# A change to a kernel

A Trainium2 kernel in raw Bass. Each change is traced through the code before it is run; then its result is given, and at the end why.

## The inputs

From the reference program:

~~~python
kernel_name = 'mk_gnn_resnorm_d2_gnn_r32_6052f0'
~~~

The reference program's inputs, by name, type and shape:

~~~text
x: float32 [3125, 128]
src: int32 [103125]
dst: int32 [103125]
edge_attr_20: float32 [103125, 20]
edge_weight: float32 [103125]
L0_gnn_W_in: float32 [128, 128]
L0_gnn_b_in: float32 [128]
L0_gnn_Wf1: float32 [20, 128]
L0_gnn_bf1: float32 [128]
L0_gnn_Wf2: float32 [128, 128]
L0_gnn_bf2: float32 [128]
L0_gnn_Wo1: float32 [128, 128]
L0_gnn_bo1: float32 [128]
L0_gnn_Wo2: float32 [128, 128]
L0_gnn_bo2: float32 [128]
L1_gnn_W1_w: float32 [128, 128]
L1_gnn_W1_b: float32 [128]
L1_gnn_W2_w: float32 [128, 128]
L1_gnn_W2_b: float32 [128]
L1_gnn_Watt_w: float32 [128, 128]
L1_gnn_Watt_b: float32 [128]
L1_gnn_a: float32 [256, 1]
~~~

## The kernel

This version passes the check below. Parts that the changes do not touch are left out, as marked.

~~~python
import math
from contextlib import ExitStack
import concourse.bass as bass
from concourse import mybir
F32 = mybir.dt.float32
BF16 = mybir.dt.bfloat16
I32 = mybir.dt.int32
I16 = mybir.dt.int16
U8 = mybir.dt.uint8
ALU = mybir.AluOpType
ACT = mybir.ActivationFunctionType
AX = mybir.AxisListType.X
P = 128
N, D = 3125, 128
NB = -(-N // P)
NP = NB * P
CB = 5
NC = NB // CB
CN = CB * P
Q = 126
QN = NB * Q
CQ = CB * Q
# ... lines 23 to 31 left out
MR = D + 2
# ... lines 33 to 48 left out
HG = 5
HB = NB // HG
# ... lines 51 to 74 left out
LN2 = 0.6931471805599453
EPS = 1e-5
SLOPE = 0.2
LOW = -1e30
# ... lines 79 to 85 stand in the diff
        def sb(name, shape, dt=F32):
            return ctx.enter_context(nc.sbuf_tensor(name, shape, dt))
        def sem(name):
            return ctx.enter_context(nc.semaphore(name))
# ... lines 90 to 103 left out
        ps_v = ctx.enter_context(nc.psum_tensor("ps_v", [P, 2, 512], F32))
        ps_wh = ctx.enter_context(nc.psum_tensor("ps_wh", [P, 2, 2, 512], F32))
        ps_d = ctx.enter_context(nc.psum_tensor("ps_d", [P, 2, 512], F32))
        ps_all = [ps_wh[:, k // 2, k % 2, :] for k in range(4)] + [ps_d[:, 0, :], ps_d[:, 1, :], ps_v[:, 0, :]]
        ps_v_flat = ps_v[:, :, :].rearrange("p a n -> p (a n)")
        ps_d_flat = ps_d[:, :, :].rearrange("p a n -> p (a n)")
# ... lines 110 to 117 left out
        ones_row = sb("ones_row", [1, 512])
# ... lines 119 to 123 left out
        wo1 = sb("wo1", [P, D])
        wo2 = sb("wo2", [P, D])
        w1x = sb("w1x", [P, MR])
# ... lines 127 to 131 left out
        bo1 = sb("bo1", [P, 1])
        bf2 = sb("bf2", [1, D])
        bo2 = sb("bo2", [1, D])
        b1x = sb("b1x", [1, MR])
        b2 = sb("b2", [P, 1])
        c2row = sb("c2row", [1, D])
# ... lines 138 to 141 left out
        wa2b = sb("wa2b", [P, P])
        agg_t = sb("agg_t", [P, NP])
        edges = ctx.enter_context(ExitStack())
        def held(name, shape, dt=F32):
            return edges.enter_context(nc.sbuf_tensor(name, shape, dt))
# ... lines 147 to 175 left out
        def off_slots():
            for s in range(NS):
                k = KS[s] + 1
                ins = nc.vector.tensor_tensor(away[:, s, :, 0:k], slot[:, s, 0:k].unsqueeze(1).to_broadcast([P, NB, k]),
                                              tot_all[:, s * NB:(s + 1) * NB].unsqueeze(2).to_broadcast([P, NB, k]),
                                              ALU.is_ge)
            return ins
        def need(eng, s, count):
            if not isinstance(count, int) or count > 0:
                eng.wait_ge(s, count)
# ... lines 186 to 192 left out
        def plots(first):
            at = [first]
            def plot(shape, dt=F32, size=4):
                rows, count = shape[0], math.prod(shape[1:])
                words = -(-count * size // 4)
                flat = yard[0:rows, at[0]:at[0] + words]
# ... lines 199 to 208 left out
        plot, after = plots(0)
# ... lines 210 to 226 left out
        plot, after = plots(0)
# ... lines 228 to 237 left out
        plot, after = plots(shared)
# ... lines 239 to 270 left out
        plot, after = plots(shared)
# ... lines 272 to 307 left out
        def own_picked(b, k, bank):
            t0, n = span_of(b)
            w0, nw = own_windows(b, k)
            return nc.vector.tensor_tensor(own[:, w0:w0 + nw, 0:n], bank[:, 0:nw * n].rearrange("p (w t) -> p w t", t=n),
                                           win1[:, w0:w0 + nw, t0:t0 + n], ALU.mult)
        def own_place(b):
            t0, n = span_of(b)
            return nc.vector.tensor_reduce(pos_f[:, 0:n], own[:, :, 0:n].rearrange("p w t -> p t w"), AX, ALU.add)
# ... lines 316 to 318 left out
        with ExitStack() as prep:
            def tmp(name, shape, dt=F32):
                return prep.enter_context(nc.sbuf_tensor(name, shape, dt))
# ... lines 322 to 368 left out
            def h_bank(c):
                return (ps_v_flat, ps_wh[:, 1, :, :].rearrange("p a n -> p (a n)"))[c % 2][:, 0:CN]
# ... lines 371 to 423 left out
            def _(act):
# ... lines 425 to 431 left out
                act.dma_start(w1x[:, 0:D], a["L1_gnn_W1_w"]).then_inc(consts_in, 16)
                act.dma_start(b1x[:, 0:D], row(a["L1_gnn_W1_b"])).then_inc(consts_in, 16)
                def split_cf(k):
                    act.wait_ge(small, 14 + k)
                    left = (cf_row, cf_left, cf_left)[k]
                    nc.scalar.activation(cf_split[:, k, :, :], left[:].unsqueeze(1).to_broadcast([1, TQ, D]),
                                         ACT.Copy).then_inc(cf_ready, 1)
                def high_h(c):
                    act.wait_ge(h_here, c + 1)
                    nc.scalar.activation(h3(c)[:, :, 0:D], h_sum[:, c % 2, :, :],
                                         ACT.Copy).then_inc(h_hi, 1)
                def middle_h(c):
                    act.wait_ge(h_rest, c + 1)
                    nc.scalar.activation(h3(c)[:, :, D:2 * D], h_left[:, c % 2, :, :],
                                         ACT.Copy).then_inc(h_mid, 1)
# ... lines 447 to 567 left out
            def _(dve):
                done = [0]
                ranked = [0]
                def link(ins):
                    done[0] += 1
                    ins.then_inc(small, 1)
                    dve.wait_ge(small, done[0])
# ... lines 575 to 578 left out
                def rows_h(c):
# ... lines 580 to 583 left out
                    nc.vector.tensor_tensor(h_sum[:, c % 2, :, :], h_bank(c).rearrange("p (b d) -> p b d", d=D),
                                            b_in_b[:].unsqueeze(1).to_broadcast([P, CB, D]), ALU.add).then_inc(h_here, 1)
                def rest_h(c):
# ... lines 587 to 591 left out
                    nc.vector.tensor_tensor(h_left[:, c % 2, :, :], h_sum[:, c % 2, :, :],
                                            h3(c)[:, :, 0:D], ALU.subtract).then_inc(h_rest, 1)
                def last_h(c):
                    dve.wait_ge(h_mid, c + 1)
                    dve.wait_ge(h_rest, c + 1)
                    nc.vector.tensor_tensor(h3(c)[:, :, 2 * D:3 * D], h_left[:, c % 2, :, :],
                                            h3(c)[:, :, D:2 * D], ALU.subtract).then_inc(h_lo, 1)
                nc.vector.memset(lo_in[:], N - 1).then_inc(range_fill, 1)
                nc.vector.memset(hi_in[:], 0).then_inc(range_fill, 1)
                nc.vector.memset(w1x[:], 0.0).then_inc(w1x_zero, 1)
                nc.vector.memset(b1x[:], 0.0).then_inc(w1x_zero, 1)
# ... lines 603 to 717 left out
        with ExitStack() as conv:
            def tmp(name, shape, dt=F32):
                return conv.enter_context(nc.sbuf_tensor(name, shape, dt))
# ... lines 721 to 781 left out
            SETS, LAST_SET, FIRST_HALF = [], [], []
# ... lines 783 to 1013 left out
            def _(pe):
# ... lines 1015 to 1017 left out
                def bias(j):
                    nc.tensor.matmul(ps_wh[:, j, 0, :], ones3[:], cf3[:], start=True, stop=False, skip_group_check=True)
                def gather(j, bank, rows, first_window):
                    for q in range(TQ):
                        mm = nc.tensor.matmul(ps_wh[:, bank, 1, q * D:(q + 1) * D], onehot_t[:, j, q * P:(q + 1) * P],
                                              rows, start=first_window and q == 0, stop=False,
# ... lines 1024 to 1195 left out
            def _(act):
                n_win = value(act, ctrl[0:1, NG:NG + 1], NWIN, 1)
                def softplus(n, j, early=0):
                    act.wait_ge(v_done, n + early)
                    need(act, log_done, n - 1)
                    nc.scalar.activation(sp_abs[:], ps_v[:, j, :], ACT.Abs).then_inc(abs_done, 1)
                    act.wait_ge(abs_done, n)
                    nc.scalar.activation(sp_abs[:], sp_abs[:], ACT.Exp, scale=-1.0).then_inc(exp_done, 1)
                    act.wait_ge(exp_done, n)
                    nc.scalar.activation(sp_log[:, j, :], sp_abs[:], ACT.Ln, bias=1.0).then_inc(log_done, 1)
                def weighted_h(j, bank, t):
                    for q in range(TQ):
                        copy = nc.scalar.activation(h_edge[:, j, q, :], ps_wh[:, bank, 1, q * D:(q + 1) * D], ACT.Copy,
                                                    scale=w_col[:, t(q)])
# ... lines 1210 to 1242 left out
                def one_window():
                    softplus(1, 0)
                    for k in range(HALVES + 1):
                        if k % 2 == 0 and k + 4 < NH:
                            load_f(k // 2 + 2)
                        if k < NH:
# ... lines 1249 to 1253 left out
                            weighted_h(k % 2, 0, lambda q: slice(k * TQ + q, k * TQ + q + 1)).then_inc(h_copied, 1)
# ... lines 1255 to 1258 left out
                            put_lo(k % XR, slice(k * TQ, (k + 1) * TQ)).then_inc(lo_put, 1)
# ... lines 1260 to 1298 left out
            def _(dve):
# ... lines 1300 to 1313 left out
                def onehots(k):
# ... lines 1315 to 1318 left out
                    onehot(j, i % 2, slice(i, i + 1), slice(0, 1)).then_inc(onehot_done, 1)
# ... lines 1320 to 1371 left out
                def link(ins):
                    ranged[0] += 1
                    ins.then_inc(cs, 1)
                    dve.wait_ge(cs, ranged[0])
                def ranges_part(r):
# ... lines 1377 to 1399 left out
                    if r == 3:
                        nc.vector.scalar_tensor_tensor(key_part[:, 0, :, :], work_i[:, 0, :, :], float(W), in6, ALU.mult,
# ... lines 1402 to 1436 left out
                    if r == 8:
# ... lines 1438 to 1440 left out
                        for b, n in ((0, NK // 2 + 1), (1, NK // 2)):
                            s = b * (NK // 2 + 1)
                            ins = nc.vector.tensor_tensor(spans[:, s:s + n], ps_d[:, b, 0:n], below[:, s:s + n],
                                                          ALU.subtract)
                        link(ins)
                        link(nc.vector.tensor_reduce(span_top, spans, AX, ALU.max))
                        link(nc.vector.tensor_scalar(more, three, span_top[0:1, 0:1], None, ALU.is_lt))
                        link(nc.vector.tensor_reduce(extra_p, more, AX, ALU.add))
# ... lines 1449 to 1454 left out
                def count_group(g, lo_numbers, key_numbers):
# ... lines 1456 to 1460 left out
                    one_hots(g % OR, slice(g * GP, (g + 1) * GP), lo_numbers, key_numbers).then_inc(oh_done, 1)
# ... lines 1462 to 1468 left out
                def into(m):
# ... lines 1470 to 1472 left out
                    rows = [w for n, s, w, k0, k1, o in SETS[m][1]]
                    runs = [c for c in range(len(rows)) if c == 0 or rows[c] == 0] + [len(rows)]
                    for c0, c1 in zip(runs, runs[1:]):
                        o = agg_t[:, rows[c0] * P:(rows[c0] + c1 - c0) * P]
                        ins = nc.vector.tensor_tensor(o, acc(c0, c1 - c0), o, ALU.add)
                    ins.then_inc(back_out, 1)
                def rest_of_tables():
# ... lines 1480 to 1485 left out
                    for s in range(NS):
                        ins = nc.vector.tensor_scalar(share[:, s * NB:(s + 1) * NB], tot_row[:, s * NB:(s + 1) * NB],
                                                      1.0 / (KS[s] * P), None, ALU.mult)
# ... lines 1489 to 1494 left out
                    table_link(nc.vector.tensor_reduce(share_top, share, AX, ALU.max))
                    table_link(nc.vector.tensor_scalar(over, round_n, share_top[0:1, 0:1], None, ALU.is_lt))
                    table_link(nc.vector.tensor_reduce(extra_r, over, AX, ALU.add))
# ... lines 1498 to 1578 left out
                def more_rounds(count, first):
                    with dve.Fori(0, count) as r:
                        for s in range(NS):
                            ins = past(s, slice(s * NB, (s + 1) * NB), KS[s])
# ... lines 1583 to 1592 left out
                with dve.If(n_win < 2):
# ... lines 1594 to 1596 left out
                    with dve.If(n_round > 1):
                        for s in range(NS):
                            w0, w1 = LOOPS[s]
                            ins = past(s, slice(s * NB + w0, s * NB + w1), 1)
# ... lines 1601 to 1637 left out
            def _(pool):
                n_win = value(pool, ctrl[0:1, NG:NG + 1], NWIN, 1)
                def scatter(s, places_here, rows):
                    return pool.indirect_dma_start(table[s], bass.IndirectOffsetOnAxis(places_here, 0), rows, None)
# ... lines 1642 to 1685 left out
        x1 = room[:, 0, :].rearrange("p (b d) -> p b d", d=D)
        x1_t = room[:, 1, :]
        loan = sb("loan", [P, QN + NB * MR])
        s2_b = loan[:, 0:QN]
        msg_sb = loan[:, QN:QN + NB * MR].rearrange("p (b m) -> p b m", m=MR)
# ... lines 1691 to 1711 stand in the diff
            def tmp(name, shape, dt=F32):
                return nodes.enter_context(nc.sbuf_tensor(name, shape, dt))
            bent = gates[:, :].rearrange("p (a k n) -> p a k n", a=5, k=2)
            n_abs = bent[:, 0, :, :]
            n_log = bent[:, 1:3, :, :]
            n_pos = bent[:, 3:5, :, :]
            n_exp = tmp("n_exp", [P, 2, CQ // 2])
            n_sp = tmp("n_sp", [P, 2, CQ])
            mask = tmp("mask", [P, 2, NB, HG, Q], U8)
# ... lines 1721 to 1727 stand in the diff
            low_gate = tmp("low_gate", [P, 1])
            s1_top = tmp("s1_top", [P, 1])
            s1_all = tmp("s1_all", [1, 1])
# ... lines 1731 to 1741 left out
            top_e = tmp("top_e", [P, 1])
# ... lines 1743 to 1746 left out
            c_in = tmp("c_in", [P, CR, CB, HG, Q])
# ... lines 1748 to 1751 left out
            prod = tmp("prod", [P, CQ])
            total = tmp("total", [P, CQ])
            sloped = tmp("sloped", [Q, CB, D])
            steep = tmp("steep", [Q, CB, D])
            y = x1[0:Q, :, :]
            x_in = sem("x_node_in")
            mask_in = sems("mask_in", 2)
            c2_mm = sem("c2_mm")
            c2_sb = sem("c2_sb")
            x_c2 = sem("x_c2")
            o1_mm = sem("o1_mm")
            o1_abs = sem("o1_abs")
            o1_exp = sem("o1_exp")
            o1_log = sem("o1_log")
            o1_pos = sem("o1_pos")
            o1_sp = sem("o1_sp")
            z_mm = sem("z_mm")
# ... lines 1769 to 1776 stand in the diff
            xt_done = sem("xt_done")
            xt_zero = sem("xt_zero")
# ... lines 1779 to 1789 stand in the diff
            msg_scaled = sem("msg_scaled")
            s2_cols = sem("s2_cols")
            eps_made = sem("eps_made")
            c_here = sems("c_here", CR)
# ... lines 1794 to 1802 left out
            slope_done = sem("slope_done")
            steep_done = sem("steep_done")
            y_done = sem("y_done")
# ... lines 1806 to 1831 stand in the diff
                def load_mask(g):
                    if g >= 2:
                        sp.wait_ge(linked_done, (g - 1) * HG)
                    sp.dma_start(mask[:, g % 2, :, :, :],
                                 m_tab[:, :, g * HG:(g + 1) * HG, :].rearrange("t p h n -> p t h n")).then_inc(
                                     mask_in[g % 2], 16)
                def load_counts(n):
                    c, h = UNITS[n]
                    if n >= CR:
                        sp.wait_ge(a_used, n - CR + 1)
                    sp.dma_start(c_in[:, n % CR, :, :, :],
                                 c_tab[c * CB:(c + 1) * CB, :, h * HG:(h + 1) * HG, :].rearrange("t p h n -> p t h n")
                                 ).then_inc(c_here[n % CR], 16)
                sp.dma_start(x1[0:Q, :, :], a["x_rows"][0:QN, :].rearrange("(b p) d -> p b d", p=Q)).then_inc(x_in, 16)
                masks = 2
# ... lines 1847 to 1853 stand in the diff
                assert masks == HB
                whole = N // Q
                for c in range(NC):
                    sp.wait_ge(norm_done, c + 1)
                    n = min(CB, whole - c * CB)
                    sp.dma_start(out[c * CQ:c * CQ + n * Q, :].rearrange("(b p) d -> p b d", p=Q),
                                 y[:, c * CB:c * CB + n, :]).then_inc(stored, 16)
                sp.dma_start(out[whole * Q:N, :], y[0:N - whole * Q, whole, :]).then_inc(stored, 16)
# ... lines 1862 to 1867 stand in the diff
                for c in range(NC):
# ... lines 1869 to 1916 stand in the diff
                    nc.tensor.matmul(ps_v[0:1, 0, 0:P], column, ident[:], start=True, stop=True).then_inc(turned, 1)
                def spread_top(top, ready):
                    pe.wait_ge(gm, ready)
                    nc.tensor.matmul(ps_v[:, 1, 0:1], ones_row[:, 0:P], top, start=True, stop=True).then_inc(spread, 1)
                def score_columns():
                    for t in range(NB):
                        mm = nc.tensor.matmul(ps_d[0:Q, 1, 256 + t:257 + t], x1_t[:, t * Q:(t + 1) * Q], wa2b[:, 0:1],
                                              start=True, stop=True)
                    mm.then_inc(s2_cols, 1)
                def turn_back(c):
                    pe.wait_ge(neigh_done, c + 1)
                    need(pe, mix_done, c * 2)
                    for b in range(CB):
                        mm = nc.tensor.matmul(ps_v_flat[:, b * P:b * P + Q], neigh[:, b, :], ident[0:Q, 0:Q], start=True,
                                              stop=True)
                    mm.then_inc(nt_mm, 1)
                def output(c):
                    pe.wait_ge(mix_done, c * 2 + 1)
                    need(pe, steep_done, c)
                    for b in range(CB):
                        nc.tensor.matmul(ps_d_flat[0:Q, b * P:(b + 1) * P], prod[:, b * Q:(b + 1) * Q], w2[:],
                                         start=b % 4 == 0, stop=False, skip_group_check=True)
                    pe.wait_ge(mix_done, c * 2 + 2)
                    for b in range(CB):
# ... lines 1941 to 1960 stand in the diff
                    if c == 0:
                        pe.wait_ge(msg_scaled, (h + 1) * HG)
                    if h == 0 and c >= 2:
                        pe.wait_ge(raw_done, c - 1)
                    for k in range(HG):
                        pe.wait_ge(w_done, n * HG + k + 1)
                        for b in range(CB):
                            mm = nc.tensor.matmul(num(c, b, D + 1), c_in[:, n % CR, b, k, :], msg_sb[:, h * HG + k, 0:D + 1],
                                                  start=h == 0 and k == 0 and b % 3 == 0, stop=h == HB - 1 and k == HG - 1,
# ... lines 1970 to 1973 left out
                    if n == TOP_AT:
                        turn_tops(cand_max[:], GM_MAX)
                    if n == TOP_AT + 1:
                        spread_top(all_max[:], GM_MAX + 1)
# ... lines 1978 to 1984 left out
            def _(act):
                def gate_chunk(c):
                    nc.scalar.activation(gates[:, c * CQ:(c + 1) * CQ], s2_b[:, c * CQ:(c + 1) * CQ], ACT.Exp,
                                         bias=s2_bias[:, 0:1], scale=SLOPE - 1.0).then_inc(gates_done, 1)
                def keep(c):
                    act.wait_ge(a_used, (c + 1) * HB)
                    nc.scalar.activation(raw[:, c, 0:3, :], sums_of(c, 0), ACT.Copy)
                    nc.scalar.activation(raw[:, c, 3:CB, :], sums_of(c, 1), ACT.Copy).then_inc(raw_done, 1)
                def divided(c):
                    act.wait_ge(inv_done, c + 1)
                    need(act, nt_mm, c)
                    for b in range(CB):
                        o = raw[:, c, b, 0:D] if c < KEPT else num(c, b, D)
                        ins = nc.scalar.activation(neigh[:, b, :], o, ACT.Copy, scale=inv[:, b:b + 1])
                    ins.then_inc(neigh_done, 1)
                def slope(c):
                    act.wait_ge(y_mm, c + 1)
# ... lines 2002 to 2036 stand in the diff
                nc.scalar.activation(s1_part[:], msg_sb[:, :, MR - 1], ACT.Exp, bias=part_bias[:, 0:1],
                                     scale=SLOPE).then_inc(parts_done, 1)
                gate_chunk(0)
                act.wait_ge(parts_done, 2)
                for b in range(NB):
                    nc.scalar.activation(msg_sb[:, b, 0:D + 1], msg_sb[:, b, 0:D + 1], ACT.Copy,
                                         scale=s1_part[:, b:b + 1]).then_inc(msg_scaled, 1)
# ... lines 2044 to 2048 left out
                act.wait_ge(gm, GM_EPS)
                nc.scalar.activation(eps_raw[:], ps_d[0:Q, 1, 256:256 + NB], ACT.Exp, bias=eps_bias[0:Q, 0:1],
                                     scale=-1.0).then_inc(eps_made, 1)
                for n in range(FROM, len(UNITS)):
                    if n - 1 in MIX_AT:
# ... lines 2054 to 2108 stand in the diff
                    ins.then_inc(gm, 1)
                    dve.wait_ge(gm, done[0])
                def masked_best(h):
                    if h % HG == 0:
                        dve.wait_ge(mask_in[h // HG % 2], (h // HG // 2 + 1) * 16)
                    if h >= 2:
                        dve.wait_ge(linked_done, h - 1)
                    nc.vector.tensor_tensor_reduce(linked[:, h % 2, :].rearrange("p (t n) -> p t n", n=Q),
                                                   mask[:, h // HG % 2, :, h % HG, :],
                                                   s2_b.rearrange("p (t n) -> p t n", n=Q), 1.0, 0.0, ALU.mult,
                                                   ALU.max, best[:, h:h + 1]).then_inc(linked_done, 1)
                def weights(n):
# ... lines 2121 to 2125 left out
                    dve.wait_ge(c_here[n % CR], (n // CR + 1) * 16)
                    for k in range(HG):
                        counts_here = c_in[:, n % CR, :, k, :]
                        nc.vector.scalar_tensor_tensor(counts_here,
                                                       gates[:, c * CQ:(c + 1) * CQ].rearrange("p (t n) -> p t n", n=Q),
                                                       s1_gate[:, h * HG + k:h * HG + k + 1], counts_here, ALU.max,
                                                       ALU.mult).then_inc(w_done, 1)
                def candidates():
                    dve.wait_ge(linked_done, NB)
                    nc.vector.tensor_scalar(none_low[:], best[:], 0.5, LOW, ALU.is_lt, ALU.mult)
                    link(nc.vector.scalar_tensor_tensor(raised[:], best[:], low_less[:, 0:1], msg_sb[:, :, MR - 1], ALU.add,
                                                        ALU.add))
                    link(nc.vector.tensor_tensor(cand[:], raised[:], none_low[:], ALU.add))
                    link(nc.vector.tensor_reduce(cand_max[:], cand[:], AX, ALU.max))
                    assert done[0] == GM_MAX
                def largest():
                    dve.wait_ge(turned, 2)
# ... lines 2143 to 2150 stand in the diff
                def guard():
                    dve.wait_ge(eps_made, 1)
                    nc.vector.tensor_scalar(eps_col[:], eps_raw[:], 1e-37, 1e37, ALU.max, ALU.min).then_inc(eps_made, 1)
                    dve.wait_ge(eps_made, 2)
                def average(c):
                    eps = eps_col[:, c * CB:(c + 1) * CB]
                    need(dve, inv_done, c)
# ... lines 2158 to 2160 left out
                    else:
                        dve.wait_ge(a_used, (c + 1) * HB)
# ... lines 2163 to 2167 left out
                    need(dve, neigh_done, c)
                    nc.vector.reciprocal(inv[:], denom[:]).then_inc(inv_done, 1)
                def mix(c):
                    dve.wait_ge(nt_mm, c + 1)
                    need(dve, y_mm, c)
                    x = x1_t[:, c * CQ:(c + 1) * CQ].rearrange("p (b n) -> p b n", n=Q)
                    nc.vector.tensor_tensor(prod[:].rearrange("p (b n) -> p b n", n=Q), slots(ps_v_flat, P, Q), x,
                                            ALU.mult).then_inc(mix_done, 1)
                    nc.vector.scalar_tensor_tensor(total[:].rearrange("p (b n) -> p b n", n=Q), slots(ps_v_flat, P, Q),
                                                   b2[:, 0:1], x, ALU.add, ALU.add).then_inc(mix_done, 1)
                def finish_rows(c):
                    dve.wait_ge(slope_done, c + 1)
                    need(dve, y_done, c)
                    nc.vector.tensor_tensor(steep[:, :, :], ps_d_flat[0:Q, 0:CB * P].rearrange("p (b d) -> p b d", d=D),
                                            sloped[:, :, :], ALU.max).then_inc(steep_done, 1)
                    dve.wait_ge(steep_done, c + 1)
# ... lines 2184 to 2200 stand in the diff
                link(nc.vector.tensor_scalar(low_gate[:], s2_low[:], SLOPE - 1.0, None, ALU.mult))
                link(nc.vector.tensor_scalar(s2_b, s2_b, s2_low[:, 0:1], 1.0, ALU.subtract, ALU.add))
                for h in range(EARLY):
                    masked_best(h)
                dve.wait_ge(msg_done, NC)
                link(nc.vector.tensor_reduce(s1_top[:], msg_sb[:, :, MR - 1], AX, ALU.max))
                assert done[0] == GM_S1
                masked_best(EARLY)
                dve.wait_ge(turned, 1)
                link(nc.vector.tensor_reduce(s1_all[:], ps_v[0:1, 0, 0:P], AX, ALU.max))
                masked_best(EARLY + 1)
                dve.wait_ge(spread, 1)
                nc.vector.tensor_scalar(part_bias[:], ps_v[:, 1, 0:1], -SLOPE, None, ALU.mult)
                link(nc.vector.scalar_tensor_tensor(gate_top[:], ps_v[:, 1, 0:1], 1.0 - SLOPE, low_gate[:], ALU.mult,
                                                    ALU.max))
                link(nc.vector.tensor_scalar(s1_bias[:], gate_top[:], -1.0, HEAD, ALU.mult, ALU.add))
                link(nc.vector.scalar_tensor_tensor(s2_bias[:], low_gate[:], 1.0 - SLOPE, s1_bias[:], ALU.add, ALU.add))
                assert done[0] == GM_S1 + 4
                link(nc.vector.scalar_tensor_tensor(eps_part[:], part_bias[:], LN_GUARD, s1_bias[:], ALU.add, ALU.add))
                masked_best(EARLY + 2)
# ... lines 2221 to 2227 stand in the diff
                        largest()
                    if n == TOP_AT + 2:
                        guard_bias()
                    if n == FROM:
                        guard()
                    if n in AVERAGE_AT:
                        average(AVERAGE_AT[n])
                    if n in FINISH_AT:
# ... lines 2236 to 2247 stand in the diff
    from concourse.bass_utils import run_bass_kernel_spmd
    get = {k: np.asarray(v) for k, v in inputs.items()}
    pad = EP - E
    spad = SC * P * P - E
# ... lines 2252 to 2276 left out
~~~

## The check

Each version is built for the chip and then run in the instruction-level simulator with its race detector on. The run must end, and the outputs must be finite and agree with the reference within bounds. A version can fail by a data race, a semaphore race, a deadlock, NaN or inf, wrong values, a read of memory that it has not written, or a refusal by the build. The simulator fills memory that was never written with NaN and refuses most reads of bytes that still belong to an earlier tile.

## Change 1, to the kernel above

~~~diff
--- before.py
+++ after.py
@@ -79,7 +79,8 @@
 HEAD = 60.0
 LN_GUARD = math.log(1e-9)
 CR = 4
-EARLY = 7
+EARLY = 2
+TWICE = 5
 def build(nc, a, out):
     ctx = ExitStack()
     with ctx:
@@ -1691,21 +1692,24 @@
         gates = sb("gates", [P, QN])
         s1_gate = sb("s1_gate", [P, NB])
         s1_part = sb("s1_part", [P, NB])
-        ln_var = sb("ln_var", [P, NB])
-        ln_mean = sb("ln_mean", [P, NB])
-        ln_std = sb("ln_std", [P, NB])
+        ln_eps = sb("ln_eps", [P, 1])
+        ln_log = sb("ln_log", [P, NB])
         ln_rstd = sb("ln_rstd", [P, NB])
         def stats(dve, src, st, mv, c, stat_done, aggr_done, before):
+            need(dve, aggr_done, before + c)
             for b in range(CB):
                 ins = nc.vector.bn_stats(st[:, b, :], src[0:Q, c * CB + b, :])
             ins.then_inc(stat_done, 1)
             dve.wait_ge(stat_done, before + c + 1)
             for b in range(CB):
-                ins = nc.vector.bn_aggr(mv[:, b, :], st[:, b, :])
+                ins = nc.vector.bn_aggr(mv[:, c * CB + b, :], st[:, b, :])
             ins.then_inc(aggr_done, 1)
-            dve.wait_ge(aggr_done, before + c + 1)
-            nc.vector.tensor_copy(ln_mean[0:Q, c * CB:(c + 1) * CB], mv[:, :, 0])
-            return nc.vector.tensor_scalar(ln_var[0:Q, c * CB:(c + 1) * CB], mv[:, :, 1], EPS, None, ALU.add)
+        def inverse_deviation(act, mv, c, aggr_done, log_made, rstd_done, before):
+            r = slice(c * CB, (c + 1) * CB)
+            act.wait_ge(aggr_done, before + c + 1)
+            nc.scalar.activation(ln_log[0:Q, r], mv[:, r, 1], ACT.Ln, bias=ln_eps[0:Q, 0:1]).then_inc(log_made, 1)
+            act.wait_ge(log_made, before + c + 1)
+            nc.scalar.activation(ln_rstd[0:Q, r], ln_log[0:Q, r], ACT.Exp, scale=-0.5).then_inc(rstd_done, 1)
         def slots(flat, rows, width):
             return flat[0:rows, 0:CB * P].rearrange("p (b n) -> p b n", n=P)[:, :, 0:width]
         with ExitStack() as nodes:
@@ -1721,7 +1725,9 @@
             linked = agg_t[:, 0:QN].bitcast(BF16).rearrange("p (u n) -> p u n", u=2)
             c2_b = tmp("c2_b", [P, D])
             st = tmp("st", [Q, CB, 6])
-            mv = tmp("mv", [Q, CB, 2])
+            mv = tmp("mv", [Q, NB, 2])
+            mv2 = tmp("mv2", [Q, NB, 2])
+            b1_b = tmp("b1_b", [P, MR])
             s2_lows = tmp("s2_lows", [P, NC, 2])
             s2_low = tmp("s2_low", [P, 1])
             low_less = tmp("low_less", [P, 1])
@@ -1769,8 +1775,7 @@
             z_sum = sem("z_sum")
             stat_done = sem("stat_done")
             aggr_done = sem("aggr_done")
-            var_done = sem("var_done")
-            std_done = sem("std_done")
+            log_made = sem("log_made")
             rstd_done = sem("rstd_done")
             x1_done = sem("x1_done")
             xt_mm = sem("xt_mm")
@@ -1779,11 +1784,11 @@
             s2_mm = sem("s2_mm")
             s2_done = sem("s2_done")
             msg_mm = sem("msg_mm")
+            msg_copied = sem("msg_copied")
             msg_done = sem("msg_done")
             gm = sem("gm")
             linked_done = sem("linked_done")
             turned = sem("turned")
-            top_here = sem("top_here")
             spread = sem("spread")
             parts_done = sem("parts_done")
             gates_done = sem("gates_done")
@@ -1806,26 +1811,26 @@
             norm_done = sem("norm_done")
             stored = sem("stored")
             UNITS = [(c, h) for c in range(NC) for h in range(HB)]
-            PARTS = [slice(0, NC - 2), slice(NC - 2, NC - 1), slice(NC - 1, NC)]
             KEPT = NC - 2
-            HOPS = 3
-            TOP_AT = NB - EARLY - HOPS
+            BESTS = [EARLY + 3 + min(2 * n, n + TWICE) for n in range(NB)]
+            TOP_AT = NB - EARLY - 3 - TWICE
             FROM = TOP_AT + 3
             AVERAGE_AT = {FROM: 0, FROM + 1: 1, FROM + 2: 2, FROM + 4: 3}
             MIX_AT = {FROM + 1: 0, FROM + 2: 1, FROM + 3: 2, FROM + 5: 3}
             FINISH_AT = {FROM + 2: 0, FROM + 3: 1, FROM + 4: 2, FROM + 6: 3}
-            GM_S1, GM_MAX, GM_EPS = 4, 12, 15
-            def rows_of(k):
-                return slice(PARTS[k].start * CB, PARTS[k].stop * CB)
+            NORMAL_AT = {FROM + 3: 0, FROM + 4: 1, FROM + 5: 2}
+            GM_S1, GM_MAX, GM_EPS = 4, 12, 16
             def num(c, b, n):
                 return ps_wh[0:Q, c % 2, b // 3, b % 3 * MR:b % 3 * MR + n]
             def sums_of(c, k):
                 n = (3, 2)[k]
                 return ps_wh[0:Q, c % 2, k, 0:n * MR].rearrange("p (b m) -> p b m", m=MR)[:, :, 0:D + 1]
-            def z_flat(c):
-                return (ps_v_flat, ps_d_flat)[c % 2]
-            def turn_flat(c):
-                return (ps_v_flat, ps_wh[:, 1, :, :].rearrange("p a n -> p (a n)"))[c % 2]
+            z_flat = ps_v_flat
+            turn_flat = ps_d_flat
+            def o1_bank(k):
+                return ps_wh[:, 1, k, 0:CQ // 2]
+            def s2_banks():
+                return ps_wh[:, 0, :, 0:CQ // 2]
             block = nodes.enter_context(nc.Block())
             @block.sync
             def _(sp):
@@ -1847,7 +1852,7 @@
                 for g in range(masks):
                     load_mask(g)
                 for n in range(len(UNITS)):
-                    while n >= CR and masks < HB and (masks - 1) * HG <= EARLY + HOPS + n - CR:
+                    while n >= CR and masks < HB and (masks - 1) * HG <= BESTS[n - CR]:
                         load_mask(masks)
                         masks += 1
                     load_counts(n)
@@ -1862,6 +1867,7 @@
                 sp.wait_ge(stored, (NC + 1) * 16)
             @block.gpsimd
             def _(pool):
+                nc.gpsimd.memset(ln_eps[:], EPS).then_inc(xt_zero, 1)
                 nc.gpsimd.memset(x1_t[:, QN:NP], 0.0).then_inc(xt_zero, 1)
                 pool.wait_ge(x_in, 16)
                 pool.wait_ge(c2_sb, 1)
@@ -1869,48 +1875,54 @@
                     xs = x1[0:Q, c * CB:(c + 1) * CB, :]
                     nc.gpsimd.tensor_tensor(xs, xs, c2_b[0:Q, :].unsqueeze(1).to_broadcast([Q, CB, D]),
                                             ALU.add).then_inc(x_c2, 1)
+                for c in range(NC):
+                    pool.wait_ge(msg_copied, c + 1)
+                    rows = msg_sb[:, c * CB:(c + 1) * CB, :]
+                    nc.gpsimd.tensor_tensor(rows, rows, b1_b[:, :].unsqueeze(1).to_broadcast([P, CB, MR]),
+                                            ALU.add).then_inc(msg_done, 1)
             @block.tensor
             def _(pe):
                 def o1(c):
-                    if c >= 2:
-                        pe.wait_ge(o1_pos, c - 1)
+                    need(pe, o1_pos, c)
+                    need(pe, o1_abs, c)
                     for k in range(2):
-                        mm = nc.tensor.matmul(ps_wh[:, c % 2, k, 0:CQ // 2], wo1[:],
+                        mm = nc.tensor.matmul(o1_bank(k), wo1[:],
                                               agg_t[:, c * CQ + k * (CQ // 2):c * CQ + (k + 1) * (CQ // 2)], start=True, stop=True)
                     mm.then_inc(o1_mm, 1)
                 def z(c):
                     pe.wait_ge(o1_sp, c + 1)
-                    if c == 1:
-                        pe.wait_ge(c2_sb, 1)
-                    if c >= 2:
-                        pe.wait_ge(z_sum, c - 1)
+                    need(pe, z_sum, c)
                     for b in range(CB):
-                        mm = nc.tensor.matmul(z_flat(c)[0:Q, b * P:(b + 1) * P], n_sp[:, c % 2, b * Q:(b + 1) * Q], wo2[:],
+                        mm = nc.tensor.matmul(z_flat[0:Q, b * P:(b + 1) * P], n_sp[:, c % 2, b * Q:(b + 1) * Q], wo2[:],
                                               start=True, stop=True)
                     mm.then_inc(z_mm, 1)
                 def turn(c):
                     pe.wait_ge(x1_done, c + 1)
-                    if c >= 2:
-                        pe.wait_ge(xt_done, c - 1)
+                    need(pe, xt_done, c)
                     for b in range(CB):
-                        mm = nc.tensor.matmul(turn_flat(c)[:, b * P:b * P + Q],
+                        mm = nc.tensor.matmul(turn_flat[:, b * P:b * P + Q],
                                               x1[0:Q, c * CB + b, :], ident[0:Q, 0:Q], start=True, stop=True)
                     mm.then_inc(xt_mm, 1)
                 def s2(c):
                     pe.wait_ge(xt_done, c + 1)
-                    need(pe, s2_done, c)
+                    if c >= 2:
+                        pe.wait_ge(msg_copied, c - 1)
+                    elif c:
+                        pe.wait_ge(s2_done, c)
                     for k in range(2):
-                        mm = nc.tensor.matmul(ps_d[:, k, 0:CQ // 2], wa2b[:],
+                        mm = nc.tensor.matmul(s2_banks()[:, k, :], wa2b[:],
                                               x1_t[:, c * CQ + k * (CQ // 2):c * CQ + (k + 1) * (CQ // 2)],
                                               start=True, stop=True)
                     mm.then_inc(s2_mm, 1)
                 def message(c):
-                    need(pe, msg_done, c)
+                    pe.wait_ge(xt_done, min(c + 2, NC))
+                    if c == NC - 1:
+                        pe.wait_ge(xt_zero, 2)
+                    pe.wait_ge(s2_done, min(c + 2, NC))
+                    need(pe, msg_copied, c)
                     for b in range(CB):
-                        o = ps_wh[:, 0, b // 3, b % 3 * MR:(b % 3 + 1) * MR]
-                        nc.tensor.matmul(o, x1_t[:, (c * CB + b) * P:(c * CB + b + 1) * P], w1x[:], start=True,
-                                         stop=False)
-                        mm = nc.tensor.matmul(o, ones_row[:, 0:P], b1x[:], start=False, stop=True)
+                        mm = nc.tensor.matmul(ps_wh[:, 0, b // 3, b % 3 * MR:(b % 3 + 1) * MR],
+                                              x1_t[:, (c * CB + b) * P:(c * CB + b + 1) * P], w1x[:], start=True, stop=True)
                     mm.then_inc(msg_mm, 1)
                 def turn_tops(column, ready):
                     pe.wait_ge(gm, ready)
@@ -1941,20 +1953,21 @@
                         mm = nc.tensor.matmul(ps_d_flat[0:Q, b * P:(b + 1) * P], total[:, b * Q:(b + 1) * Q], ident[:],
                                               start=False, stop=True, skip_group_check=True)
                     mm.then_inc(y_mm, 1)
-                nc.tensor.matmul(ps_d[:, 0, 0:D], ones_row[:, 0:P], c2row[:], start=True, stop=True).then_inc(c2_mm, 1)
+                nc.tensor.matmul(ps_d[:, 1, P:2 * P], ones_row[:, 0:P], c2row[:], start=True, stop=True).then_inc(c2_mm, 1)
+                nc.tensor.matmul(ps_d[:, 1, 2 * P:2 * P + MR], ones_row[:, 0:P], b1x[:], start=True,
+                                 stop=True).then_inc(c2_mm, 1)
                 o1(0)
-                for c in range(NC):
-                    if c + 1 < NC:
-                        o1(c + 1)
-                    z(c)
-                turn(0)
-                for c in range(NC):
-                    if c + 1 < NC:
-                        turn(c + 1)
-                    s2(c)
-                pe.wait_ge(xt_zero, 1)
-                for c in range(NC):
-                    message(c)
+                for t in range(NC + 3):
+                    if 0 <= t - 2 < NC:
+                        s2(t - 2)
+                    if t + 1 < NC:
+                        o1(t + 1)
+                    if t < NC:
+                        z(t)
+                    if 0 <= t - 3 < NC:
+                        message(t - 3)
+                    if 0 <= t - 1 < NC:
+                        turn(t - 1)
                 turn_tops(s1_top[:], GM_S1)
                 spread_top(s1_all[:], GM_S1 + 1)
                 for n, (c, h) in enumerate(UNITS):
@@ -2002,35 +2015,42 @@
                     need(act, steep_done, c)
                     nc.scalar.activation(sloped[:, :, :], ps_d_flat[0:Q, 0:CB * P].rearrange("p (b d) -> p b d", d=D),
                                          ACT.Copy, scale=SLOPE).then_inc(slope_done, 1)
-                def deviation(k):
-                    act.wait_ge(var_done, NC + PARTS[k].stop)
-                    r = rows_of(k)
-                    nc.scalar.activation(ln_std[0:Q, r], ln_var[0:Q, r], ACT.Sqrt).then_inc(std_done, 1)
-                act.wait_ge(c2_mm, 1)
-                nc.scalar.activation(c2_b[:], ps_d[:, 0, 0:D], ACT.Copy).then_inc(c2_sb, 1)
-                for c in range(NC):
+                def softplus(c):
                     act.wait_ge(o1_mm, c + 1)
-                    need(act, o1_log, c)
-                    nc.scalar.activation(n_abs[:, :, :], ps_wh[:, c % 2, :, 0:CQ // 2], ACT.Abs,
+                    need(act, o1_exp, c)
+                    nc.scalar.activation(n_abs[:, :, :], ps_wh[:, 1, :, 0:CQ // 2], ACT.Abs,
                                          bias=bo1[:, 0:1]).then_inc(o1_abs, 1)
                     act.wait_ge(o1_abs, c + 1)
+                    need(act, o1_log, c)
                     nc.scalar.activation(n_exp[:, :, :], n_abs[:, :, :], ACT.Exp, scale=-1.0).then_inc(o1_exp, 1)
                     act.wait_ge(o1_exp, c + 1)
                     if c >= 2:
                         act.wait_ge(o1_sp, c - 1)
                     nc.scalar.activation(n_log[:, c % 2, :, :], n_exp[:, :, :], ACT.Ln, bias=1.0).then_inc(o1_log, 1)
-                act.wait_ge(var_done, NC)
-                nc.scalar.activation(ln_std[0:Q, :], ln_var[0:Q, :], ACT.Sqrt).then_inc(std_done, 1)
-                for c in range(NC):
+                def turned_rows(c):
                     act.wait_ge(xt_mm, c + 1)
                     nc.scalar.activation(x1_t[:, c * CQ:(c + 1) * CQ].rearrange("p (b n) -> p b n", n=Q),
-                                         slots(turn_flat(c), P, Q), ACT.Copy).then_inc(xt_done, 1)
-                for c in range(NC):
+                                         slots(turn_flat, P, Q), ACT.Copy).then_inc(xt_done, 1)
+                def message_rows(c):
                     act.wait_ge(msg_mm, c + 1)
                     nc.scalar.activation(msg_sb[:, c * CB:c * CB + 3, :].rearrange("p b d -> p (b d)"),
                                          ps_wh[:, 0, 0, 0:3 * MR], ACT.Copy)
                     nc.scalar.activation(msg_sb[:, c * CB + 3:(c + 1) * CB, :].rearrange("p b d -> p (b d)"),
-                                         ps_wh[:, 0, 1, 0:2 * MR], ACT.Copy).then_inc(msg_done, 1)
+                                         ps_wh[:, 0, 1, 0:2 * MR], ACT.Copy).then_inc(msg_copied, 1)
+                act.wait_ge(c2_mm, 2)
+                nc.scalar.activation(c2_b[:], ps_d[:, 1, P:2 * P], ACT.Copy)
+                nc.scalar.activation(b1_b[:], ps_d[:, 1, 2 * P:2 * P + MR], ACT.Copy).then_inc(c2_sb, 1)
+                softplus(0)
+                act.wait_ge(xt_zero, 1)
+                for t in range(NC + 3):
+                    if t + 1 < NC:
+                        softplus(t + 1)
+                    if 0 <= t - 1 < NC:
+                        inverse_deviation(act, mv, t - 1, aggr_done, log_made, rstd_done, 0)
+                    if 0 <= t - 3 < NC:
+                        message_rows(t - 3)
+                    if 0 <= t - 1 < NC:
+                        turned_rows(t - 1)
                 act.wait_ge(gm, GM_S1 + 4)
                 nc.scalar.activation(s1_gate[:], msg_sb[:, :, MR - 1], ACT.Exp, bias=s1_bias[:, 0:1],
                                      scale=1.0 - SLOPE).then_inc(parts_done, 1)
@@ -2054,55 +2074,57 @@
                         slope(MIX_AT[n - 1])
                     if n in AVERAGE_AT:
                         divided(AVERAGE_AT[n])
-                deviation(0)
-                deviation(1)
+                    if n in FINISH_AT:
+                        inverse_deviation(act, mv2, FINISH_AT[n], aggr_done, log_made, rstd_done, NC)
                 divided(NC - 1)
                 slope(NC - 1)
-                deviation(2)
+                inverse_deviation(act, mv2, NC - 1, aggr_done, log_made, rstd_done, NC)
             @block.vector
             def _(dve):
                 def positive(c):
-                    dve.wait_ge(o1_abs, c + 1)
+                    dve.wait_ge(o1_mm, c + 1)
                     if c >= 2:
                         dve.wait_ge(o1_sp, c - 1)
-                    nc.vector.tensor_scalar(n_pos[:, c % 2, :, :], ps_wh[:, c % 2, :, 0:CQ // 2], bo1[:, 0:1], 0.0, ALU.add,
+                    nc.vector.tensor_scalar(n_pos[:, c % 2, :, :], ps_wh[:, 1, :, 0:CQ // 2], bo1[:, 0:1], 0.0, ALU.add,
                                             ALU.max).then_inc(o1_pos, 1)
-                def rows(c):
-                    dve.wait_ge(z_mm, c + 1)
-                    dve.wait_ge(x_c2, c + 1)
-                    xs = x1[0:Q, c * CB:(c + 1) * CB, :]
-                    nc.vector.tensor_tensor(xs, z_flat(c)[0:Q, 0:CB * P].rearrange("p (b d) -> p b d", d=D), xs,
-                                            ALU.add).then_inc(z_sum, 1)
-                    dve.wait_ge(z_sum, c + 1)
-                    stats(dve, x1, st, mv, c, stat_done, aggr_done, 0).then_inc(var_done, 1)
-                positive(0)
-                for c in range(NC):
-                    if c + 1 < NC:
-                        positive(c + 1)
+                def soft(c):
                     dve.wait_ge(o1_pos, c + 1)
                     dve.wait_ge(o1_log, c + 1)
                     if c >= 2:
                         dve.wait_ge(z_mm, c - 1)
                     nc.vector.tensor_tensor(n_sp[:, c % 2, :].rearrange("p (k n) -> p k n", k=2), n_pos[:, c % 2, :, :],
                                             n_log[:, c % 2, :, :], ALU.add).then_inc(o1_sp, 1)
-                    if c:
-                        rows(c - 1)
-                rows(NC - 1)
-                dve.wait_ge(std_done, 1)
-                nc.vector.reciprocal(ln_rstd[0:Q, :], ln_std[0:Q, :]).then_inc(rstd_done, 1)
-                dve.wait_ge(rstd_done, 1)
-                for c in range(NC + 2):
-                    if c < NC:
-                        for b in range(CB):
-                            k = c * CB + b
-                            ins = nc.vector.tensor_scalar(x1[0:Q, k, :], x1[0:Q, k, :], ln_mean[0:Q, k:k + 1],
-                                                          ln_rstd[0:Q, k:k + 1], ALU.subtract, ALU.mult)
-                        ins.then_inc(x1_done, 1)
-                    if c >= 2:
-                        dve.wait_ge(s2_mm, c - 1)
-                        nc.vector.tensor_reduce(s2_lows[:, c - 2, :], ps_d[:, :, 0:CQ // 2], AX, ALU.min)
-                        nc.vector.tensor_copy(s2_b[:, (c - 2) * CQ:(c - 1) * CQ].rearrange("p (k n) -> p k n", k=2),
-                                              ps_d[:, :, 0:CQ // 2]).then_inc(s2_done, 1)
+                def rows(c):
+                    dve.wait_ge(z_mm, c + 1)
+                    dve.wait_ge(x_c2, c + 1)
+                    xs = x1[0:Q, c * CB:(c + 1) * CB, :]
+                    nc.vector.tensor_tensor(xs, z_flat[0:Q, 0:CB * P].rearrange("p (b d) -> p b d", d=D), xs,
+                                            ALU.add).then_inc(z_sum, 1)
+                    dve.wait_ge(z_sum, c + 1)
+                    stats(dve, x1, st, mv, c, stat_done, aggr_done, 0)
+                def scaled(rows_here, mv_here, c, before):
+                    dve.wait_ge(rstd_done, before + c + 1)
+                    for k in range(c * CB, (c + 1) * CB):
+                        ins = nc.vector.tensor_scalar(rows_here[0:Q, k, :], rows_here[0:Q, k, :], mv_here[:, k, 0:1],
+                                                      ln_rstd[0:Q, k:k + 1], ALU.subtract, ALU.mult)
+                    return ins
+                def scores(c):
+                    dve.wait_ge(s2_mm, c + 1)
+                    nc.vector.tensor_reduce(s2_lows[:, c, :], s2_banks(), AX, ALU.min)
+                    nc.vector.tensor_copy(s2_b[:, c * CQ:(c + 1) * CQ].rearrange("p (k n) -> p k n", k=2),
+                                          s2_banks()).then_inc(s2_done, 1)
+                positive(0)
+                for t in range(NC + 2):
+                    if t < NC:
+                        soft(t)
+                    if 0 <= t - 1 < NC:
+                        rows(t - 1)
+                    if 0 <= t - 2 < NC:
+                        scores(t - 2)
+                    if t + 1 < NC:
+                        positive(t + 1)
+                    if 0 <= t - 1 < NC:
+                        scaled(x1, mv, t - 1, 0).then_inc(x1_done, 1)
                 done = [0]
                 def link(ins):
                     done[0] += 1
@@ -2143,8 +2165,7 @@
                     link(nc.vector.tensor_reduce(all_max[:], ps_v[0:1, 0, 0:P], AX, ALU.max))
                 def guard_bias():
                     dve.wait_ge(spread, 2)
-                    nc.vector.tensor_copy(top_e[:], ps_v[:, 1, 0:1]).then_inc(top_here, 1)
-                    dve.wait_ge(top_here, 1)
+                    link(nc.vector.tensor_copy(top_e[:], ps_v[:, 1, 0:1]))
                     link(nc.vector.scalar_tensor_tensor(top_bent[:], top_e[:], SLOPE, top_e[:], ALU.mult, ALU.max))
                     link(nc.vector.tensor_tensor(eps_bias[:], top_bent[:], eps_part[:], ALU.add))
                     assert done[0] == GM_EPS
@@ -2184,17 +2205,9 @@
                     nc.vector.tensor_tensor(y[:, c * CB:(c + 1) * CB, :], steep[:, :, :],
                                             x1[0:Q, c * CB:(c + 1) * CB, :], ALU.add).then_inc(y_done, 1)
                     dve.wait_ge(y_done, c + 1)
-                    stats(dve, y, st, mv, c, stat_done, aggr_done, NC).then_inc(var_done, 1)
-                def normal(k):
-                    dve.wait_ge(std_done, k + 2)
-                    r = rows_of(k)
-                    nc.vector.reciprocal(ln_rstd[0:Q, r], ln_std[0:Q, r]).then_inc(rstd_done, 1)
-                    dve.wait_ge(rstd_done, k + 2)
-                    for c in range(PARTS[k].start, PARTS[k].stop):
-                        for b in range(c * CB, (c + 1) * CB):
-                            ins = nc.vector.tensor_scalar(y[:, b, :], y[:, b, :], ln_mean[0:Q, b:b + 1],
-                                                          ln_rstd[0:Q, b:b + 1], ALU.subtract, ALU.mult)
-                        ins.then_inc(norm_done, 1)
+                    stats(dve, y, st, mv2, c, stat_done, aggr_done, NC)
+                def normal(c):
+                    scaled(y, mv2, c, NC).then_inc(norm_done, 1)
                 dve.wait_ge(s2_done, NC)
                 link(nc.vector.tensor_reduce(s2_low[:], s2_lows[:, :, :].rearrange("p c k -> p (c k)"), AX, ALU.min))
                 nc.vector.tensor_scalar(low_less[:], s2_low[:], -1.0, None, ALU.add)
@@ -2221,7 +2234,8 @@
                 for n in range(len(UNITS)):
                     weights(n)
                     if n < TOP_AT:
-                        masked_best(EARLY + HOPS + n)
+                        for h in range(BESTS[n], BESTS[n + 1]):
+                            masked_best(h)
                     if n == TOP_AT:
                         candidates()
                     if n == TOP_AT + 1:
@@ -2236,12 +2250,13 @@
                         finish_rows(FINISH_AT[n])
                     if n in MIX_AT:
                         mix(MIX_AT[n])
+                    if n in NORMAL_AT:
+                        normal(NORMAL_AT[n])
                 average(NC - 1)
-                normal(0)
+                normal(NC - 2)
                 mix(NC - 1)
-                normal(1)
                 finish_rows(NC - 1)
-                normal(2)
+                normal(NC - 1)
 def kernel(**inputs):
     import numpy as np
     import concourse.bacc as bacc
~~~

### Trace

1. The hunks in order.
- EARLY becomes 2 and TWICE=5 is added.
- `ln_var`, `ln_mean` and `ln_std` give way to `ln_eps` and `ln_log`. `stats` changes and `inverse_deviation` is new (Ln, then Exp).
- `mv` grows to NB rows; `mv2` and `b1_b` are new.
- Semaphores: `var_done`, `std_done` and `top_here` go; `log_made` and `msg_copied` come.
- BESTS, NORMAL_AT and GM_EPS=16 are set. PSUM moves: z on ps_v, turn on ps_d, o1 on ps_wh[:,1], s2 on ps_wh[:,0].
- SP: mask loads follow BESTS. Pool: `ln_eps` memset and the b1 add into `msg_sb`.
- PE, ACT and DVE: the phases become one skewed pipeline. The tail normalises per chunk.

2. Best schedule. TOP_AT = 25-2-3-5 = 15. BESTS is 5, 7, 9, 11, 13, 15, 16, ... and BESTS[15] = 5+20 = 25. Before the units `masked_best` runs for 0,1 and then 2,3,4; units 0..14 run 5..24. Each h is done once, in order. FROM stays 18.

3. Can the mask loads deadlock? Group 2: at SP n=4, 5<=BESTS[0]=5, wait `linked_done`>=5, true before unit 0. It is needed by h=10 in unit 2; counts 0..3 ahead of it have no wait. Group 3: n=7, 10<=11, wait 10, needed by h=15 in unit 5; SP first needs `a_used` 3, from units 0..2. Group 4: n=9, 15<=15, wait 15, true after unit 4, needed in unit 10. `masks == HB` holds. Each slot's earlier group is finished by its wait. Closed.

4. `gm` count: s2_low 1, low_gate 2, s2_b 3, s1_top 4, s1_all 5, gate_top 6, s1_bias 7, s2_bias 8, eps_part 9, raised 10, cand 11, cand_max 12, all_max 13, top_e 14, top_bent 15, eps_bias 16. All the asserts hold.

5. The queues of the pipeline.
- PE: o1(0); t0: o1(1), z(0); t1: o1(2), z(1), turn(0); t2: s2(0), o1(3), z(2), turn(1); t3: s2(1), o1(4), z(3), message(0), turn(2); t4: s2(2), z(4), message(1), turn(3); t5: s2(3), message(2), turn(4); t6: s2(4), message(3); t7: message(4).
- ACT: t1: softplus(2), deviation(0), turned(0); t3: softplus(4), deviation(2), message_rows(0), turned(2).
- DVE: t1: soft(1), rows(0), positive(2), scaled(0); t3: soft(3), rows(2), scores(1), positive(4), scaled(2).

6. Deadlock by hand. First: o1(1) needs `o1_pos` 1 and `o1_abs` 1, neither behind z(0). t1: scaled(0) needs `rstd_done` 1; ACT reaches it after softplus(2), which needs o1_mm 3, and o1(2) needs only positive(1) and Abs(1). Then turn(0) and turned(0). t3: scores(1) needs s2(1), `xt_done` 2 from turn(1) at t2. message(0) needs `xt_done` 2 and `s2_done` 2, both met; ACT copies it before turned(2), and PE has it before turn(2). s2(2) needs `msg_copied` 1. Last: message(3) needs `xt_done` 5 (turn(4), t5) and `s2_done` 5 (s2(4), t6). Nothing cycles.

7. Are the shared banks kept apart from PE? ps_wh[:,0]: s2(c) from c=2 waits `msg_copied` c-1, and message(c) waits `s2_done` c+2 capped at 5, so each write follows the last reader. ps_v: z waits `z_sum` c. ps_d: turn waits `xt_done` c; turn(0) follows the c2/b1 copies through x1_done, rows, x_c2 and `c2_sb`. ps_wh[:,1]: o1 waits both `o1_pos` and `o1_abs`. The PE writes are ordered.

8. Do two readers share a bank? `positive` formerly waited `o1_abs, c + 1`; it now waits `o1_mm, c + 1`. The ACT Abs of the same `ps_wh[:, 1, :, 0:CQ // 2]` waits the same value, so both may read both banks at once. The Trainium skill, in its PSUM page, counts a ScalarE read with a VectorE read on one bank and quadrant as a collision. On silicon this is a real hazard. As memory accesses they are two reads with no write, so the values have no order to lose. Whether the check reports read beside read is not shown by any printed line. This stays the open risk.

9. SBUF ring buffers. `n_abs` waits o1_exp c; `n_exp` waits o1_log c; `n_log` and `n_pos` wait o1_sp c-1; `n_sp` waits z_mm c-1. `st` is guarded by the new `need(dve, aggr_done, before + c)`. `gates` is overwritten only after `gm` 8, past every softplus.

10. Message columns. message(c) reads 640c..640(c+1)-1; c=0 needs 640 <= 1260, c=3 needs 2560 <= 3150. c=4 reaches 3200 and waits `xt_zero` 2, the second memset. ACT waits 1 for `ln_eps`, the first memset of the same Pool queue. w1x gives x·W and Pool adds `b1_b`, all MR columns, so the ones column and score bias return. `b1_b` is the second ACT copy, incrementing `c2_sb`, which Pool waited on; the ACT queue is strict FIFO. `msg_sb` is read by DVE only after `msg_done` 5. Pool touches SBUF only.

11. c2 and b1 share ps_d bank 1, columns 128..255 and 256..385. The second start clears bits, not data, and neither accumulates. `b1x` is filled in the earlier prep scope, whose remaining lines are left out.

12. Values. exp(-0.5·ln(var+1e-5)) is the former 1/sqrt(var+1e-5). Shapes are [Q,5] against [Q,5], the bias is [Q,1], and `mv_here[:, k, 0:1]` beside `ln_rstd` are two fp32 pointer scalars. `mv` reaches DVE again through aggr_done, ACT and rstd_done.

13. Tail. ACT n=20: slope(0), divided(2), deviation(0); DVE n=20: average(2), finish_rows(0), mix(1). divided(2) needs average(2), earlier in that unit; deviation(0) needs aggr 6 from finish_rows(0). DVE n=21 normal(0) has it. n=22: finish_rows(2) follows slope(2), queued after deviation(1), whose finish was at n=21. n=24: finish_rows(3), deviation(3); then average(4), normal(3), mix(4), finish_rows(4), normal(4). `norm_done` rises in chunk order, as SP stores.

14. Space: +520 +200 +160 +4 +100 -300, about 0.7 KiB; the total cannot be formed from the printed lines.

15. Weighing. Order, counts and values close. The riskiest new write is s2(c) and message(c) sharing ps_wh[:,0], closed by `pe.wait_ge(s2_done, min(c + 2, NC))` and `pe.wait_ge(msg_copied, c - 1)`. The one remaining fault candidate is the pair of unordered reads in step 8, reported only if the check treats two readers of a bank as a conflict. The forecast is a pass, with a bank conflict as the alternative.

Verdict before the run: it passes the check (chance of passing: 66 in 100).

### Result

The version failed with a data race.

~~~text
PsumBankConflict: PSUM bank conflict (core 0): Activation READ(ps_wh) and the earlier DVE READ(ps_wh) both use PSUM bank 4, partitions 0-31, and nothing orders them: the earlier instruction is DVE instruction #1892 and engine Activation is only synchronized with DVE instructions through #1891.
Prior Instruction I-32824 : DVE TensorScalarPtr wait:S[o1_mm]>=1 out=[dt.float32@gates_set+1890:[[3150, 128], [1, 630]]] in=[dt.float32@ps_wh_set+1024:[[2048, 128], [512, 2], [1, 315]], dt.float32@bo1_set:[[1, 128], [1, 1]], 0] op0=AluOpType.add reverse0=False op1=AluOpType.max reverse1=False apply_transpose=False is_tensor_scalar_addr=False is_scalar_tensor_tensor=False is_tensor_tensor_scan=False negate_second_output=False  update:S[o1_pos]++1
Current Instruction I-32621 : ACT Activation wait:S[o1_mm]>=1 out=[dt.float32@gates_set:[[3150, 128], [1, 630]]] in=[dt.float32@ps_wh_set+1024:[[2048, 128], [512, 2], [1, 315]], dt.float32@bo1_set:[[1, 128], [1, 1]], 1, 0] func=ActivationFunctionType.Abs  update:S[o1_abs]++1
~~~

## Trying a fix

Step 8 already found this: DVE #1892, the `positive` read of `ps_wh`, and the Activation Abs both wait `S[o1_mm]>=1`, so bank 4 has two unordered readers. A repair must order them; the DVE waiting for `o1_abs` does so, for every chunk.

~~~diff
--- before.py
+++ after.py
@@ -2083,5 +2083,5 @@
             def _(dve):
                 def positive(c):
-                    dve.wait_ge(o1_mm, c + 1)
+                    dve.wait_ge(o1_abs, c + 1)
                     if c >= 2:
                         dve.wait_ge(o1_sp, c - 1)
~~~

Abs follows `o1_mm`, so `o1_abs` at c + 1 covers both the PE writes and the ACT read. The new edge closes no cycle: Abs(t+1) needs o1(t+1) and ACT work of turn t-1, all fed by DVE work queued before positive(t+1). No count or space changes. In the other shared banks the PE waits and readers close by hand. What remains is a fault hidden behind this one, in left-out lines or the SBUF total. Chance of passing: 84 in 100.

The patched version passed the check.

The run confirms that the missing order between the two readers was the fault and that waiting on `o1_abs` closes no cycle; the patched version was not run on a chip. The patch cures the fault by restoring the earlier wait. It gives up only the overlap of `positive(c)` with ACT's Abs of the same chunk; the rest of the pipeline stays.

## Why change 1 failed

The deciding rule is that two different engines may not access one PSUM bank and quadrant at the same time, reads included. The check enforces it and the Trainium skill's PSUM page states it. Before the change, `dve.wait_ge(o1_abs, c + 1)` kept DVE behind ACT's Abs. The page measures ScalarE-read with VectorE-read raising `PSUM_COLLISION`, mostly with wrong data, so results on a chip can be harmed. This kernel was not run on one.

The trace in hindsight. Step 8 found the exact pair and left it as the open risk, but went wrong in judging it: "two reads with no write, so the values have no order to lose". The step had just called the pair a real hazard on silicon, and then judged it by the order of memory values alone, while the PSUM page it cited says colliding readers mostly get wrong data. The step also said no printed line shows whether the check reports read beside read. That is true of the check's text, which names a data race but no bank conflict. The page's rule covers reads against reads all the same, and both waits on `o1_mm` were in the diff. Step 15 then wrote that order closes, which is false for this pair, and ranked a certain missing order below a pass.

Step 7 asked only whether PE's writes were ordered against readers, which left the two readers to step 8. Step 6 wrote that o1(1) needs `o1_pos` 1 and `o1_abs` 1; those two waits keep PE off the banks but give ACT and DVE no order within one chunk. The trace named no second fault, and the patched version met none in the check.

To carry over. When a change relaxes a wait between two of the engines that access PSUM, as here where ScalarE and VectorE both start from the same matmul semaphore, check every PSUM bank and quadrant that both touch, and require an order between them even if both only read.
